# The overflow-slot bound in the flag that chooses between the compressed path and the dense path

A Trainium2 kernel in raw Bass, reviewed for correctness before it was run.

## The reference

~~~python
import numpy as np
import jax
import jax.numpy as jnp
def _softmax(x, axis=-1):
    return jax.nn.softmax(x, axis=axis)
def _gelu(x):
    return jax.nn.gelu(x, approximate=True)
def _silu(x):
    return jax.nn.silu(x)
def _sigmoid(x):
    return jax.nn.sigmoid(x)
def _layernorm(x, axis=-1, eps=1e-5):
    m = jnp.mean(x, axis=axis, keepdims=True)
    v = jnp.var(x, axis=axis, keepdims=True)
    return (x - m) / jnp.sqrt(v + eps)
def _scatter_add(tgt, idx, src, axis=0):
    return tgt.at[idx].add(src)
def _segment_sum(src, seg, n):
    return jax.ops.segment_sum(src, seg, n)
kernel_name = 'mk_adj_resnorm_d2_adj_64_948a06'
def setup_inputs(seed: int = 0):
    np.random.seed(seed)
    _w = jnp.asarray
    def _rec_inputs():
        import jax
        import jax.numpy as jnp
        _gk = jax.random.key(seed)
        x = -0.006082 + 1.001 * jax.random.normal(jax.random.fold_in(_gk, 1), (128, 128, 64), jnp.float32)
        _w = (1.0 + jnp.arange(128, dtype=jnp.float32)) ** -0.5
        _w = _w / _w.mean()
        _pij = jnp.clip(0.0625 * _w[:, None] * _w[None, :], 0.0, 1.0)
        _a = jax.random.uniform(jax.random.fold_in(_gk, 2), (128, 128, 128)) < _pij
        _a = jnp.logical_or(_a, jnp.swapaxes(_a, -1, -2))
        _a = jnp.logical_or(_a, jnp.eye(128, dtype=bool))
        _af = _a.astype(jnp.float32)
        _af = _af * jax.random.uniform(jax.random.fold_in(_gk, 3), (128, 128, 128), jnp.float32, 0.05, 4.42607)
        adj = _af
        return x, adj
    x, adj = _rec_inputs()
    def _L0_gnn_setup():
        import jax, jax.numpy as jnp
        import numpy as np
        key = jax.random.key(seed)
        ks = jax.random.split(key, 6)
        B, N, F, H, O = (2, 512, 64, 192, 64)
        x = jax.random.normal(ks[0], (B, N, F), dtype=jnp.float32)
        adj = jax.random.normal(ks[1], (B, N, N), dtype=jnp.float32)
        W1 = jax.random.normal(ks[2], (2 * F, H), dtype=jnp.float32) * (1.0 / np.sqrt(2 * F))
        b1 = jax.random.normal(ks[3], (H,), dtype=jnp.float32) * 0.02
        W2 = jax.random.normal(ks[4], (H, O), dtype=jnp.float32) * (1.0 / np.sqrt(H))
        b2 = jax.random.normal(ks[5], (O,), dtype=jnp.float32) * 0.02
        return {'x': x, 'adj': adj, 'W1': W1, 'b1': b1, 'W2': W2, 'b2': b2}
    _L0_gnn_all = _L0_gnn_setup()
    _L0_gnn_in = {k: v for k, v in _L0_gnn_all.items() if k in ('W1', 'b1', 'W2', 'b2', )}
    del _L0_gnn_all
    def _L1_gnn_setup():
        import jax, jax.numpy as jnp
        import numpy as np
        B, N, H = (4, 4096, 64)
        key = jax.random.key(seed)
        ks = jax.random.split(key, 12)
        s = 1.0 / np.sqrt(H)
        h = jax.random.normal(ks[0], (B, N, H), dtype=jnp.float32)
        A = jax.random.uniform(ks[1], (B, N, N), dtype=jnp.float32)
        W1 = jax.random.normal(ks[2], (H, H), dtype=jnp.float32) * s
        b1 = jnp.zeros((H,), dtype=jnp.float32)
        W2 = jax.random.normal(ks[3], (H, H), dtype=jnp.float32) * s
        b2 = jnp.zeros((H,), dtype=jnp.float32)
        W_ih = jax.random.normal(ks[4], (3 * H, H), dtype=jnp.float32) * s
        b_ih = jnp.zeros((3 * H,), dtype=jnp.float32)
        W_hh = jax.random.normal(ks[5], (3 * H, H), dtype=jnp.float32) * s
        b_hh = jnp.zeros((3 * H,), dtype=jnp.float32)
        return {'h': h, 'A': A, 'W1': W1, 'b1': b1, 'W2': W2, 'b2': b2, 'W_ih': W_ih, 'b_ih': b_ih, 'W_hh': W_hh, 'b_hh': b_hh}
    _L1_gnn_all = _L1_gnn_setup()
    _L1_gnn_in = {k: v for k, v in _L1_gnn_all.items() if k in ('W1', 'b1', 'W2', 'b2', 'W_ih', 'b_ih', 'W_hh', 'b_hh', )}
    del _L1_gnn_all
    return {
        "x": x,
        "adj": adj,
        "L0_gnn_W1": _L0_gnn_in["W1"],
        "L0_gnn_b1": _L0_gnn_in["b1"],
        "L0_gnn_W2": _L0_gnn_in["W2"],
        "L0_gnn_b2": _L0_gnn_in["b2"],
        "L1_gnn_W1": _L1_gnn_in["W1"],
        "L1_gnn_b1": _L1_gnn_in["b1"],
        "L1_gnn_W2": _L1_gnn_in["W2"],
        "L1_gnn_b2": _L1_gnn_in["b2"],
        "L1_gnn_W_ih": _L1_gnn_in["W_ih"],
        "L1_gnn_b_ih": _L1_gnn_in["b_ih"],
        "L1_gnn_W_hh": _L1_gnn_in["W_hh"],
        "L1_gnn_b_hh": _L1_gnn_in["b_hh"],
    }
def reference(x, adj, L0_gnn_W1, L0_gnn_b1, L0_gnn_W2, L0_gnn_b2, L1_gnn_W1, L1_gnn_b1, L1_gnn_W2, L1_gnn_b2, L1_gnn_W_ih, L1_gnn_b_ih, L1_gnn_W_hh, L1_gnn_b_hh):
    import jax
    import jax.numpy as jnp
    def _L0_gnn_ref(x, adj, W1, b1, W2, b2):
        import jax, jax.numpy as jnp
        import numpy as np
        F = x.shape[-1]
        mask = (adj > 0.0).astype(x.dtype)
        W1a, W1b = (W1[:F], W1[F:])
        xj_proj = x @ W1a
        diff = x[:, :, None, :] - x[:, None, :, :]
        h = jax.nn.relu(xj_proj[:, :, None, :] + diff @ W1b + b1)
        hm = jnp.einsum('bjkh,bjk->bjh', h, mask)
        deg = jnp.sum(mask, axis=-1)
        return hm @ W2 + deg[..., None] * b2
    def _L1_gnn_ref(h, A, W1, b1, W2, b2, W_ih, b_ih, W_hh, b_hh):
        import jax, jax.numpy as jnp
        import numpy as np
        B, N, H = (4, 4096, 64)
        m = jax.nn.relu(jnp.einsum('bnh,hk->bnk', h, W1) + b1)
        m = jax.nn.relu(jnp.einsum('bnh,hk->bnk', m, W2) + b2)
        msg = jax.nn.relu(jnp.einsum('bij,bjh->bih', A, m))
        gi = jnp.einsum('bnh,gh->bng', msg, W_ih) + b_ih
        gh = jnp.einsum('bnh,gh->bng', h, W_hh) + b_hh
        i_r, i_z, i_n = jnp.split(gi, 3, axis=-1)
        h_r, h_z, h_n = jnp.split(gh, 3, axis=-1)
        r = jax.nn.sigmoid(i_r + h_r)
        z = jax.nn.sigmoid(i_z + h_z)
        n = jnp.tanh(i_n + r * h_n)
        return (1.0 - z) * n + z * h
    x = _layernorm(x + _L0_gnn_ref(x, adj, L0_gnn_W1, L0_gnn_b1, L0_gnn_W2, L0_gnn_b2), axis=-1)
    x = _layernorm(x + _L1_gnn_ref(x, adj, L1_gnn_W1, L1_gnn_b1, L1_gnn_W2, L1_gnn_b2, L1_gnn_W_ih, L1_gnn_b_ih, L1_gnn_W_hh, L1_gnn_b_hh), axis=-1)
    return x
_drawn_inputs = setup_inputs
def setup_inputs(seed=0):
    import zlib
    import numpy as np
    out = dict(_drawn_inputs(seed))
    spreads = {'L1_gnn_b1': (0.0, 0.1),
     'L1_gnn_b2': (0.0, 0.1),
     'L1_gnn_b_ih': (0.0, 0.8),
     'L1_gnn_b_hh': (0.0, 0.8)}
    factors = {'L0_gnn_b1': 3.024}
    for name, (base, spread) in spreads.items():
        noise = np.random.default_rng([zlib.crc32(name.encode()), seed]).standard_normal(out[name].shape)
        drawn = base * np.exp(spread * noise) if base else spread * noise
        out[name] = jnp.asarray(drawn.astype(out[name].dtype))
    for name, factor in factors.items():
        out[name] = (out[name] * factor).astype(out[name].dtype)
    return out
~~~

## The kernel before

This version passed the check below.

Parts that the change does not touch are left out, as marked.

~~~python
from contextlib import ExitStack
import numpy as np
import concourse.bass as bass
from concourse import mybir
F32 = mybir.dt.float32
BF16 = mybir.dt.bfloat16
F16 = mybir.dt.float16
I32 = mybir.dt.int32
I16 = mybir.dt.int16
U16 = mybir.dt.uint16
ALU = mybir.AluOpType
ACT = mybir.ActivationFunctionType
AX = mybir.AxisListType
NB = 128
N = 128
F = 64
H = 192
GB = 8
NG = NB // GB
PG = GB // 2
NQ = NB // 4
HALF = 64
C0 = 9
C1 = 6
NV_MAX = 64
NTH = -(-(HALF - C0) // C1)
EPS = 1e-5
SCALE = 256.0
S2_MOST, S2_LEAST = 16384.0, 32.0
CN_MOST, CN_LEAST = 4.0, 1.0 / 64
B1_MOST = 128.0
NT = 4
NA = 5
RX = 3
RY = 3
CI = 0
CTR = CI + 128
CTX = CTR + 128
CTI = CTX + 128
CIO = CTI + 128
CTH = CIO + 64
CSL = CTH + NTH
CML = CSL + 3
CMR = CML + 128
CC0 = CMR + 256
CC1 = CC0 + 64
NC = CC1 + 64
ORDER = (
    ("p", "t", "rp", "t", "pd", "t", "rd", "p", "rd", "p", "rd", "p", "rd", "p", "rd", "p", "rd", "pd"),
    ("p", "t", "dp", "t", "pd", "t", "d", "pd", "d", "pd", "d", "pd", "d", "pd", "d", "pd", "d", "pd"),
)
MAIN = (
    "cb mask ct ctb cm nv nvc ss wm vl dx dy sx sy xr ln gt y wv bp gbs flag fsum "
    "rn off rt gov xov vpr nn seed gx gy sov o0 xg m1 m2 msg gate yt "
    "xh s2 q8 am ao xo vh nnc ini so sq xgc m1c m2c msc sig tanh cn "
    "ms ones ov xl db im pow gd h "
    "dc dw dg dT0 dT1 dT2 dT3 dT4 dX0 dX1 dX2 dX3 dN0 dN1 dW0 dW1 dW2 dV0 dV1 dV2 out"
).split()
DENSE = (
    "nd mk sm gx gu gn ua st o0 xg m1 m2 msg gate yt "
    "stc xr sq xgc m1c m2c msc sig tanh "
    "ln gt y pow gd h dA dT0 dX0 out"
).split()
def constants():
    c = np.zeros((128, NC), np.float32)
    i = np.arange(128)
    before = i[:, None] <= i[None, :]
    c[:, CI:CI + 128] = np.eye(128)
    c[:, CTR:CTR + 128] = (before & (i[:, None] // HALF == i[None, :] // HALF)) + 128 * np.eye(128)
    c[:, CTX:CTX + 128] = i[:, None] < i[None, :]
    c[:, CTI:CTI + 128] = before
    c[:, CIO:CIO + 64] = np.arange(64)[None, :]
    c[:, CTH:CTH + NTH] = (C0 + C1 * np.arange(NTH))[None, :]
    c[:, CSL:CSL + 3] = i[:, None] == np.arange(3)[None, :]
    c[0, CML:CML + 128] = -C1
    c[1, CML:CML + 128] = -(C0 + 128)
    c[0, CMR:CMR + 256] = np.arange(256) % NV_MAX
    c[1, CMR:CMR + 256] = 1
    c[0:64, CC0:CC0 + 64] = np.eye(64) - 1 / 64
    c[64:128, CC1:CC1 + 64] = np.eye(64) - 1 / 64
    return c
class Lane:
    def __init__(self, engine):
        self.engine = engine
        self.met = {}
    def wait_ge(self, sem, value):
        if value > self.met.get(sem.name, 0):
            self.engine.wait_ge(sem, value)
            self.met[sem.name] = value
class Banks:
    def __init__(self):
        self.gates = {6: [], 7: []}
        self.held = []
        self.turn = 0
    def spare(self, n=1):
        while len(self.held) > 2 - n:
            yield
    def take(self, n=1):
        b = min(x for x in (6, 7) if x not in self.held)
        if n == 1 and self.turn % 2 and not self.held:
            b = 7
        self.turn += 1
        self.held += range(b, b + n)
        return b, [gate for i in range(n) for gate in self.gates[b + i]]
    def give(self, b, name, value, n=1):
        for k in range(b, b + n):
            self.held.remove(k)
            self.gates[k] = [(name, value)]
def follow(order, stages):
    def do(stage, *args):
        if stage in stages:
            stages[stage](*args)
    order(do)
DW = 14
GRAPH = (0, 2, 1, 3)
DG = 2 * (2 + 12 + 1)
def build(nc, adj, adjt, xt, xn, w1, w1bt, b1, w2, b2, w1g, b1g, w2g, b2g, wih, bih, whh, bhh, cst, out):
    ctx = ExitStack()
    with ctx:
        def sb(name, shape, dt=F32):
            return ctx.enter_context(nc.sbuf_tensor(name, shape, dt))
        main = {n: ctx.enter_context(nc.semaphore(n)) for n in MAIN}
        dense = {**main, **{n: ctx.enter_context(nc.semaphore("g_" + n)) for n in DENSE}}
        cs = sb("cs", [128, NC])
        idb = sb("idb", [128, 128], BF16)
        trt = sb("trt", [128, 128], BF16)
        trx = sb("trx", [128, 128], BF16)
        tri = sb("tri", [128, 128], BF16)
        iot = sb("iot", [128, 64], BF16)
        mlr = sb("mlr", [2, 384], BF16)
        on1 = sb("on1", [128, 128], BF16)
        c7 = sb("c7", [128, 1], U16)
        wa = sb("wa", [128, 2, H])
        wuv = sb("wuv", [128, 2, H])
        wus = sb("wus", [128, H])
        wbt = sb("wbt", [128, 2, F])
        w2r = sb("w2r", [128, 3, F])
        w2c = sb("w2c", [128, 3, F])
        w2s = sb("w2s", [128, 3, F])
        b2r = sb("b2r", [128, F])
        b2c = sb("b2c", [128, F])
        wst = sb("wst", [128, 8])
        bs = sb("bs", [3, H + F])
        bs1 = sb("bs1", [128, H])
        bp = sb("bp", [3, 3, H + F], BF16)
        be = sb("be", [3, H + F])
        br = sb("br", [3, H], BF16)
        br2 = sb("br2", [3, GB, F], BF16)
        BD1 = sb("BD1", [128, 128])
        BD2 = sb("BD2", [128, 128])
        BDC = sb("BDC", [128, 128])
        BI = sb("BI", [128, 3, 128])
        BH = sb("BH", [128, 3, 128])
        gb = sb("gb", [128, 7])
        gbs = sb("gbs", [128, 2])
        AT = [sb(f"AT{i}", [128, GB, 128]) for i in range(NA)]
        XT = [sb(f"XT{i}", [128, PG, 128]) for i in range(NT)]
        XN = [sb(f"XN{i}", [128, GB, F]) for i in range(2)]
        XHL = [sb(f"XHL{i}", [128, GB, 2, F], F16) for i in range(2)]
        MT = [sb(f"MT{i}", [128, GB, 128], BF16) for i in range(2)]
        Q8 = [sb(f"Q8{i}", [128, GB, 128], BF16) for i in range(2)]
        CT = sb("CT", [128, GB, 2])
        CM = sb("CM", [128, GB, 2, NTH])
        NV = sb("NV", [128, GB, 2], BF16)
        N12 = [sb(f"N12{i}", [128, GB, 2], BF16) for i in range(2)]
        NVC = [sb(f"NVC{i}", [128, GB], BF16) for i in range(2)]
        DEG = [sb(f"DEG{i}", [128, GB]) for i in range(2)]
        VE = sb("VE", [128, NB, 2])
        S2 = sb("S2", [128, NG])
        SQ = sb("SQ", [128, GB, F])
        JK = sb("JK", [128, GB * F])
        SE = sb("SE", [128, GB, 2, 64], BF16)
        SI = [sb(f"SI{i}", [128, GB, 2, 64], BF16) for i in range(2)]
        OV = [sb(f"OV{i}", [128, GB, 2, 64], BF16) for i in range(2)]
        AM = [sb(f"AM{i}", [128, 4, 320], I16) for i in range(2)]
        WM = [sb(f"WM{i}", [128, 4, 320], U16) for i in range(2)]
        WA = [sb(f"WA{i}", [128, 4, 384], U16) for i in range(3)]
        WB = [sb(f"WB{i}", [128, 4, 256], U16) for i in range(3)]
        VN = [sb(f"VN{i}", [128, 2, 4, H], F16) for i in range(2)]
        VA = [sb(f"VA{i}", [128, 4, H], F16) for i in range(3)]
        VB = [sb(f"VB{i}", [128, 4, H], F16) for i in range(3)]
        XO = [sb(f"XO{i}", [128, 4, 128]) for i in range(2)]
        OT = [sb(f"OT{i}", [128, 4, 128]) for i in range(4)]
        NNB = [sb(f"NNB{i}", [128, 6, 128]) for i in range(2)]
        DX = [sb(f"DX{i}", [128, 4, 256], U16) for i in range(RX)]
        DY = [sb(f"DY{i}", [128, 4, 128], U16) for i in range(RY)]
        AC = [sb(f"AC{i}", [128, 3, 512]) for i in range(3)]
        SO = [sb(f"SO{i}", [128, 4, F]) for i in range(2)]
        DB = [sb(f"DB{i}", [128, GB, F]) for i in range(4)]
        XR = [sb(f"XR{i}", [128, GB, F]) for i in range(2)]
        X1 = sb("X1", [128, GB, F])
        st = sb("st", [128, 4, GB])
        XG = sb("XG", [128, PG, 128])
        M1 = sb("M1", [128, PG, 128])
        M2 = sb("M2", [128, GB, F])
        MS = sb("MS", [128, PG, 128])
        GR = sb("GR", [128, 512])
        GZ = sb("GZ", [128, 512])
        GN = sb("GN", [128, 512])
        GT = sb("GT", [128, 512])
        NF = 6
# ... lines 202 to 204 left out
        Y = sb("Y", [128, GB, F])
        YO = sb("YO", [128, GB, F])
        PS = ctx.enter_context(nc.psum_tensor("PS", [128, 8, 512], F32))
# ... lines 208 to 278 left out
        def finish(steps):
            for n, _ in enumerate(steps):
                assert n < 99, "waits for a bank that nothing gives back"
        def finish(steps):
            for n, _ in enumerate(steps):
                assert n < 99, "waits for a bank that nothing gives back"
        def main_order(do):
# ... lines 286 to 717 left out
            def norm2(g):
                ve.wait_ge(s["y"], g + 1)
                ve.wait_ge(s["out"], 16 * g)
                norm(Y[:], YO[:], 2 * g + 1)
            return {"norm1": norm1, "gt": gt, "gt_in": gt_in, "y": y, "norm2": norm2}
        def vector_main(e):
            ve, s = Lane(e), main
            def consts():
                ve.wait_ge(s["dc"], 16)
                e.tensor_copy(idb[:], cs[:, CI:CI + 128])
                e.tensor_copy(trt[:], cs[:, CTR:CTR + 128])
                e.tensor_copy(trx[:], cs[:, CTX:CTX + 128])
                e.tensor_copy(tri[:], cs[:, CTI:CTI + 128])
                e.tensor_copy(iot[:], cs[:, CIO:CIO + 64])
                e.tensor_copy(mlr[:], cs[0:2, CML:CML + 384])
                e.tensor_copy(BDC[:, 0:64], cs[:, CC0:CC0 + 64])
                e.tensor_copy(BDC[:, 64:128], cs[:, CC1:CC1 + 64]).then_inc(s["cb"], 1)
            def mask(g):
                ve.wait_ge(s[f"dT{g % NA}"], 16 * (g // NA + 1))
                ve.wait_ge(s["nn"], 4 * (g - 1))
                e.tensor_scalar(MT[g % 2][:], AT[g % NA][:], 0.0, None, ALU.is_gt).then_inc(s["mask"], 1)
            def count(g):
                i = g % 2
                ve.wait_ge(s["q8"], 2 * g + 2)
                ends = Q8[i][:].rearrange("p b (k n) -> p b k n", k=2)[:, :, :, 63]
                ve.wait_ge(s["cm"], g)
                ve.wait_ge(s["db"], g - 1)
                e.tensor_scalar(CT[:], ends, 127.5, -128.0, ALU.is_gt, ALU.mult).then_inc(s["ct"], 1)
                ve.wait_ge(s["ct"], 2 * g + 1)
                e.tensor_tensor(CT[:], CT[:], ends, ALU.add).then_inc(s["ct"], 1)
                ve.wait_ge(s["ct"], 2 * g + 2)
                e.tensor_tensor(CM[:], CT[:].unsqueeze(3).to_broadcast([128, GB, 2, NTH]),
                                cs[:, CTH:CTH + NTH].unsqueeze(1).unsqueeze(1).to_broadcast([128, GB, 2, NTH]),
                                ALU.is_gt).then_inc(s["cm"], 1)
                e.tensor_tensor(DEG[i][:], CT[:, :, 0], CT[:, :, 1], ALU.add).then_inc(s["ctb"], 1)
                ve.wait_ge(s["cm"], g + 1)
                ve.wait_ge(s["off"], g)
                with nc.allow_low_precision(reason="counts up to 10"):
                    e.tensor_reduce(NV[:], CM[:], AX.X, ALU.add).then_inc(s["nv"], 1)
                ve.wait_ge(s["nv"], g + 1)
                ve.wait_ge(s["gov"], 2 * (g - 1))
                ve.wait_ge(s["nn"], 4 * (g - 1))
                e.tensor_scalar(N12[i][:], NV[:], float(C1), None, ALU.mult)
                e.tensor_tensor(NVC[i][:], NV[:, :, 0], NV[:, :, 1], ALU.add).then_inc(s["nvc"], 1)
                ve.wait_ge(s["nvc"], 2 * g + 1)
                e.tensor_scalar(NVC[i][:], NVC[i][:], -float(C1), -2.0 * C0, ALU.mult, ALU.add).then_inc(s["nvc"], 1)
            def off(g, b, gates):
                io = iot[:].unsqueeze(1).to_broadcast([128, 2 * GB, 64])
                ve.wait_ge(s["off"], g + 1)
                ve.wait_ge(s["ov"], g)
                e.tensor_tensor(SE[:].rearrange("p b k n -> p (b k) n"), io,
                                PS[:, b, 0:2 * GB].unsqueeze(2).to_broadcast([128, 2 * GB, 64]), ALU.is_ge).then_inc(s["ss"], 1)
                ve.wait_ge(s["gov"], 2 * (g - 1))
                e.tensor_tensor(SI[g % 2][:].rearrange("p b k n -> p (b k) n"), io,
                                PS[:, b, 2 * GB:4 * GB].unsqueeze(2).to_broadcast([128, 2 * GB, 64]), ALU.is_ge)
                e.tensor_copy(VE[:, g * GB:(g + 1) * GB, :].rearrange("p b k -> p (b k)"),
                              PS[:, b, 2 * GB:4 * GB]).then_inc(s["ss"], 1)
            def words(q):
                ve.wait_ge(s["am"], q + 1)
                ve.wait_ge(s["ao"], q + 1)
                ve.wait_ge(s["ms"], 1)
                ve.wait_ge(s[f"dW{(q - 2) % 3}"], 128 * ((q - 2) // 3 + 1) if q > 1 else 0)
                e.tensor_tensor(WM[q % 2][:], c7[:].unsqueeze(2).to_broadcast([128, 4, 320]), AM[q % 2][:].bitcast(U16),
                                ALU.logical_shift_left).then_inc(s["wm"], 1)
            def v(q, k, b, gates):
                ve.wait_ge(s["vh"], 2 * q + k + 1)
                vn = VN[q % 2]
                e.tensor_tensor(vn[:, 1, 2 * k:2 * k + 2, :], PS[:, b, :].rearrange("p (j n) -> p j n", j=2)[:, :, 0:H],
                                vn[:, 0, 2 * k:2 * k + 2, :], ALU.subtract).then_inc(s["vl"], 1)
            def bits(dst, src, f):
                return e.tensor_scalar(dst, src, 14 - 2 * f, 0xC000, ALU.logical_shift_left, ALU.bitwise_and)
            def dgen_a(q, n):
                k = 9 * q + n - 1
                d = DX[k % RX]
                ve.wait_ge(s[f"dW{q % 3}"], 128 * (q // 3 + 1))
                ve.wait_ge(s["gx"], k - RX + 1)
                if n <= C1:
                    last = bits(d[:], WA[q % 3][:, :, 128:384], n - 1)
                elif n < 9:
                    last = bits(d[:, :, 0:128], WA[q % 3][:, :, 128:256], n - 1)
                else:
                    last = bits(d[:, :, 0:128], WA[q % 3][:, :, 0:128], n - 8)
                last.then_inc(s["dx"], 1)
            def taken_b(k):
                return 9 * (k // 10) + max(k % 10, 1)
            def dgen_b(q, n):
                k = 10 * q + n
                d = DY[k % RY]
                ve.wait_ge(s["gy"], taken_b(k - RY))
                if n == 0:
                    last = e.tensor_scalar(d[:].bitcast(BF16), WA[q % 3][:, :, 0:128], 28.0, 2.0, ALU.is_equal, ALU.mult)
                elif n < 9:
                    last = bits(d[:], WB[q % 3][:, :, 128:256], n - 1)
                else:
                    last = bits(d[:], WB[q % 3][:, :, 0:128], n - 8)
                last.then_inc(s["dy"], 1)
            def round_a(q, n):
                b, ac = 3 * (q % 2), AC[q % 3]
                ve.wait_ge(s["gx"], 9 * q + n)
                if n == 1:
                    ve.wait_ge(s["im"], 2 * q + 2)
                else:
                    ve.wait_ge(s["sx"], 9 * q + n - 1)
                src, dst = PS[:, b:b + 3, :], ac[:]
                if n > C1:
                    src, dst = tiles(src)[:, :, 0:128], tiles(dst)[:, :, 0:128]
                else:
                    src, dst = src.rearrange("p b n -> p (b n)"), dst.rearrange("p b n -> p (b n)")
                e.scalar_tensor_tensor(dst, src, 0.0, dst, ALU.max, ALU.add).then_inc(s["sx"], 1)
            def round_b(q, n):
                b = 3 * (q % 2)
                ve.wait_ge(s["gy"], 9 * q + n)
                if n == 1:
                    ve.wait_ge(s["sx"], 9 * q + 9)
                else:
                    ve.wait_ge(s["sy"], 9 * q + n - 1)
                dst = tiles(AC[q % 3][:])[:, :, 0:128]
                e.scalar_tensor_tensor(dst, tiles(PS[:, b:b + 3, :])[:, :, 0:128], 0.0, dst, ALU.max,
                                       ALU.add).then_inc(s["sy"], 1)
            def out0(q, b, gates):
                g, c = q // 2, slice(4 * (q % 2), 4 * (q % 2) + 4)
                ve.wait_ge(s["o0"], q + 1)
                ve.wait_ge(s["db"], g + 1)
                ve.wait_ge(s["ln"], 6 * (g - 2) + 3)
                e.tensor_tensor(XR[g % 2][:, c, :].rearrange("p b n -> p (b n)"), PS[:, b, 0:256],
                                DB[g % 4][:, c, :].rearrange("p b n -> p (b n)"), ALU.add).then_inc(s["xr"], 1)
            def fold():
                ve.wait_ge(s["dw"], 16 * DW)
                ve.wait_ge(s["ms"], 1)
                v = s["wv"]
                e.tensor_scalar(wuv[:, 1, :], wa[:, 1, :], 0.5 * SCALE, None, ALU.mult)
                e.tensor_tensor(wus[:], wa[:, 0, :], wa[:, 1, :], ALU.add)
                e.tensor_reduce(wst[:, 0:3], w2r[:], AX.X, ALU.add)
                e.tensor_reduce(wst[:, 3:4], b2r[:], AX.X, ALU.add)
                e.tensor_scalar(be[:, 0:H], bs[:, 0:H], -0.5 * SCALE, None, ALU.mult)
                e.tensor_copy(be[:, H:H + F], bs[:, H:H + F]).then_inc(v, 1)
                ve.wait_ge(v, 1)
                e.tensor_scalar(wuv[:, 0, :], wus[:], SCALE, None, ALU.mult)
                e.tensor_scalar(wus[:], wus[:], SCALE, None, ALU.mult).then_inc(s["bp"], 1)
                e.scalar_tensor_tensor(w2c[:], wst[:, 0:3].unsqueeze(2).to_broadcast([128, 3, F]), -1.0 / F, w2r[:],
                                       ALU.mult, ALU.add)
                e.scalar_tensor_tensor(b2c[:], wst[:, 3:4].to_broadcast([128, F]), -1.0 / F, b2r[:], ALU.mult, ALU.add)
                e.tensor_copy(bp[:, 0, :], be[:]).then_inc(s["bp"], 1)
                ve.wait_ge(s["bp"], 2)
                e.tensor_scalar(w2s[:], w2c[:], 1.0 / SCALE, None, ALU.mult)
                e.tensor_tensor(be[:], be[:], bp[:, 0, :], ALU.subtract).then_inc(s["bp"], 1)
                ve.wait_ge(s["bp"], 3)
                e.tensor_copy(bp[:, 1, :], be[:]).then_inc(s["bp"], 1)
                ve.wait_ge(s["bp"], 4)
                e.tensor_tensor(be[:], be[:], bp[:, 1, :], ALU.subtract).then_inc(s["bp"], 1)
                ve.wait_ge(s["bp"], 5)
                e.tensor_copy(bp[:, 2, :], be[:]).then_inc(s["bp"], 1)
                ve.wait_ge(s["bp"], 6)
                e.tensor_scalar(be[:], bp[:, 0, :], cs[0:3, CSL:CSL + 1], None, ALU.mult).then_inc(s["bp"], 1)
                ve.wait_ge(s["bp"], 7)
                e.scalar_tensor_tensor(be[:], bp[:, 1, :], cs[0:3, CSL + 1:CSL + 2], be[:], ALU.mult, ALU.add).then_inc(s["bp"], 1)
                ve.wait_ge(s["bp"], 8)
                e.scalar_tensor_tensor(be[:], bp[:, 2, :], cs[0:3, CSL + 2:CSL + 3], be[:], ALU.mult, ALU.add).then_inc(v, 1)
                ve.wait_ge(v, 2)
                e.tensor_copy(br[:], be[:, 0:H])
                e.tensor_copy(br2[:], be[:, H:H + F].unsqueeze(1).to_broadcast([3, GB, F])).then_inc(v, 1)
            def bias():
                ve.wait_ge(s["dg"], 16 * DG)
                e.tensor_tensor(gbs[:], gb[:, 0:2], gb[:, 3:5], ALU.add).then_inc(s["gbs"], 1)
            def flag(b, gates):
                ve.wait_ge(s["s2"], NG)
                ve.wait_ge(s["cn"], 2)
                ve.wait_ge(s["ss"], 2 * NG)
                e.tensor_reduce(ft[:, 0:1], VE[:].rearrange("p b k -> p (b k)"), AX.X, ALU.max)
                e.tensor_reduce(ft[:, 1:2], S2[:], AX.X, ALU.max)
                e.tensor_reduce(ft[:, 2:3], S2[:], AX.X, ALU.min)
                e.tensor_reduce(ft[:, 3:4], wst[:, 4:6], AX.X, ALU.max)
                e.tensor_reduce(ft[:, 4:5], wst[:, 4:6], AX.X, ALU.min)
                e.tensor_reduce(ft[:, 5:6], bs1[:], AX.X, ALU.max, apply_absolute_value=True).then_inc(s["flag"], 1)
                ve.wait_ge(s["flag"], 1)
                for k, (bound, op) in enumerate(((NV_MAX + 0.5, ALU.is_gt), (S2_MOST, ALU.is_gt), (S2_LEAST, ALU.is_lt),
                                                 (CN_MOST, ALU.is_gt), (CN_LEAST, ALU.is_lt), (B1_MOST, ALU.is_gt))):
                    last = e.tensor_scalar(fb[:, k:k + 1], ft[:, k:k + 1], bound, None, op)
                last.then_inc(s["flag"], 1)
                ve.wait_ge(s["fsum"], 1)
                e.tensor_copy(fi[:], PS[0:1, b, 0:1]).then_inc(s["flag"], 1)
            follow(main_order, {"consts": consts, "mask": mask, "count": count, "off": off, "words": words, "v": v,
                                "dgen_a": dgen_a, "dgen_b": dgen_b, "round_a": round_a, "round_b": round_b, "out0": out0,
                                "fold": fold, "bias": bias, "flag": flag, **vector_layer1(e, ve, s)})
        def vector_dense(e):
            ve, s = Lane(e), dense
            def mask(g):
                ve.wait_ge(s["dA"], 16)
                e.tensor_scalar(AT[1][:], AT[1][:], 0.0, None, ALU.is_gt).then_inc(s["mk"], 1)
                ve.wait_ge(s["mk"], 1)
                e.tensor_reduce(DEG[0][:], AT[1][:], AX.X, ALU.add).then_inc(s["nd"], 1)
            def source(p, m):
                a, r, b = m // 32 % 2, m % 32, 2 * (m % 2)
                t = AC[1][:].rearrange("p b n -> p (b n)")[:, 0:4 * H].rearrange("p (d n) -> p d n", d=4)
                part = AC[2][:, 2, 0:H]
                total = AC[2][:, a, 0:H]
                ve.wait_ge(s["ua"], p + 1)
                ve.wait_ge(s["gn"], m + 1)
                ve.wait_ge(s["sm"], 4 * m)
                src = PS[:, b:b + 2, :].rearrange("p b (s n) -> p (b s) n", s=2)[:, :, 0:H]
                e.scalar_tensor_tensor(t, src, -2.0, AC[0][:, a:a + 1, 0:H].to_broadcast([128, 4, H]), ALU.mult,
                                       ALU.add).then_inc(s["sm"], 1)
                ve.wait_ge(s["sm"], 4 * m + 1)
                e.scalar_tensor_tensor(t, t, 0.0, AT[1][:, 2 * p + a, 4 * r:4 * r + 4].unsqueeze(2).to_broadcast([128, 4, H]),
                                       ALU.max, ALU.mult).then_inc(s["sm"], 1)
                ve.wait_ge(s["sm"], 4 * m + 2)
                e.tensor_reduce(part, t.rearrange("p d n -> p n d"), AX.X, ALU.add).then_inc(s["sm"], 1)
                ve.wait_ge(s["sm"], 4 * m + 3)
                if r == 0:
                    ve.wait_ge(s["st"], p)
                    e.tensor_copy(total, part).then_inc(s["sm"], 1)
                else:
                    e.tensor_tensor(total, total, part, ALU.add).then_inc(s["sm"], 1)
            def out0(p, b, gates):
                ve.wait_ge(s["o0"], p + 1)
                ve.wait_ge(s["nd"], 1)
                for c in range(2):
                    k = 2 * p + c
                    last = e.scalar_tensor_tensor(XR[0][:, k, :], b2c[:], DEG[0][:, k:k + 1], PS[:, b, 64 * c:64 * c + 64],
                                                  ALU.mult, ALU.add)
                last.then_inc(s["gx"], 1)
            follow(dense_order, {"mask": mask, "source": source, "out0": out0, **vector_layer1(e, ve, s)})
        def scalar_layer1(e, ac, s):
            def norm1(g):
                ac.wait_ge(s["xr"], 2 * g + 2)
                ac.wait_ge(s["ln"], 6 * g - 2)
                e.activation(SQ[:], XR[g % 2][:], ACT.Square).then_inc(s["sq"], 1)
            def xg(g, b, gates):
                ac.wait_ge(s["xg"], g + 1)
                ac.wait_ge(s["h"], g)
                e.activation(XGf, PS[:, b, :], ACT.Copy).then_inc(s["xgc"], 1)
            def m1(g, b, gates):
                ac.wait_ge(s["m1"], g + 1)
                ac.wait_ge(s["dg"], 16 * DG)
                e.activation(M1[:].rearrange("p k n -> p (k n)"), PS[:, b, :], ACT.Relu, bias=gb[:, 6:7]).then_inc(s["m1c"], 1)
            def m2(g, b, gates):
                ac.wait_ge(s["m2"], g + 1)
                e.activation(M2[:].rearrange("p b n -> p (b n)"), PS[:, b, :], ACT.Relu).then_inc(s["m2c"], 1)
            def msg(g, b, gates):
                ac.wait_ge(s["msg"], g + 1)
                e.activation(MSf, PS[:, b, :], ACT.Relu).then_inc(s["msc"], 1)
            def gate_i(g, k, b, gates):
                ac.wait_ge(s["gate"], 4 * g + k + 1)
                ac.wait_ge(s["gbs"], 1)
                dst = GZ if k else GR
                e.activation(dst[:], PS[:, b, :], ACT.Sigmoid, bias=gbs[:, k:k + 1]).then_inc(s["sig"], 1)
            def tanh(g):
                ac.wait_ge(s["gt"], 2 * g + 2)
                e.activation(GN[:], GT[:], ACT.Tanh, bias=gb[:, 2:3]).then_inc(s["tanh"], 1)
            def norm2(g):
                ac.wait_ge(s["y"], g + 1)
                ac.wait_ge(s["ln"], 6 * g + 1)
                e.activation(SQ[:], Y[:], ACT.Square).then_inc(s["sq"], 1)
            return {"norm1": norm1, "xg": xg, "m1": m1, "m2": m2, "msg": msg, "gate_i": gate_i, "tanh": tanh, "norm2": norm2}
        def scalar_main(e):
            ac, s = Lane(e), main
            def rank_n(q, b, gates):
                g, c = q // 2, 4 * (q % 2)
                ac.wait_ge(s["rn"], q + 1)
                ac.wait_ge(s["gov"], 2 * (g - 1))
                e.activation(Q8[g % 2][:, c:c + 4, :].rearrange("p b n -> p (b n)"), PS[:, b, :], ACT.Copy).then_inc(s["q8"], 1)
            def split_x(g):
                ac.wait_ge(s[f"dN{g % 2}"], 16 * (g // 2 + 1))
                ac.wait_ge(s["xov"], 2 * (g - 1))
                e.activation(XHL[g % 2][:, :, 0, :], XN[g % 2][:], ACT.Copy).then_inc(s["xh"], 1)
                ac.wait_ge(s["s2"], g)
                ac.wait_ge(s["cn"], 2 if g else 0)
                e.activation(JK[:], XN[g % 2][:].rearrange("p b n -> p (b n)"), ACT.Square,
                             accum_out=S2[:, g:g + 1]).then_inc(s["s2"], 1)
            def rank_t(q, b, gates):
                am = AM[q % 2]
                src = PS[:, b, :].rearrange("p (i n) -> p i n", i=4)
                ac.wait_ge(s["rt"], q + 1)
                ac.wait_ge(s["wm"], q - 1)
                e.activation(am[:, :, 128:256], src, ACT.Copy, scale=2.0, bias=-258.0)
                e.activation(am[:, :, 0:128], src, ACT.Copy, scale=2.0, bias=-272.0).then_inc(s["am"], 1)
            def rank_ov(q, b, gates):
                ac.wait_ge(s["gov"], q + 1)
                e.activation(AM[q % 2][:, :, 256:320], PS[:, b, 0:256].rearrange("p (i n) -> p i n", i=4), ACT.Copy,
                             scale=2.0, bias=-2.0)
                ac.wait_ge(s["o0"], q - 3)
                e.activation(OT[q % 4][:].rearrange("p i n -> p (i n)"), PS[:, b, 256:512].bitcast(BF16),
                             ACT.Copy).then_inc(s["ao"], 1)
            def x_ov(q, b, gates):
                ac.wait_ge(s["xov"], q + 1)
                ac.wait_ge(s["seed"], q - 1)
                e.activation(XO[q % 2][:].rearrange("p i n -> p (i n)"), PS[:, b, :], ACT.Copy).then_inc(s["xo"], 1)
            def v(q, k, b, gates):
                ac.wait_ge(s["vpr"], 2 * q + k + 1)
                ac.wait_ge(s[f"dV{(q - 2) % 3}"], 64 * ((q - 2) // 3 + 1) if q > 1 else 0)
                e.activation(VN[q % 2][:, 0, 2 * k:2 * k + 2, :], PS[:, b, :].rearrange("p (a n) -> p a n", a=2)[:, :, 0:H],
                             ACT.Copy).then_inc(s["vh"], 1)
            def surplus(q, k, b, gates):
                ac.wait_ge(s["nn"], 2 * q + k + 1)
                ac.wait_ge(s["im"], 2 * (q - 1))
                if k == 0:
                    dst, src = NNB[q % 2][:, 0:4, :], PS[:, b, :]
                else:
                    dst, src = NNB[q % 2][:, 4:6, :], PS[:, b, 0:256]
                e.activation(dst.rearrange("p i n -> p (i n)"), src, ACT.Copy).then_inc(s["nnc"], 1)
            def seeds(q):
                b = 3 * (q % 2)
                ac.wait_ge(s["seed"], q + 1)
                ac.wait_ge(s["o0"], q - 2)
                ac.wait_ge(s["sov"], q - 2)
                e.activation(tiles(AC[q % 3][:])[:, :, 0:128], tiles(PS[:, b:b + 3, :])[:, :, 0:128], ACT.Relu).then_inc(s["ini"], 1)
            def s_ov(q, b, gates):
                ac.wait_ge(s["sov"], q + 1)
                ac.wait_ge(s["o0"], q - 1)
                e.activation(SO[q % 2][:].rearrange("p i n -> p (i n)"), PS[:, b, 0:256], ACT.Copy).then_inc(s["so"], 1)
            def fold():
                ac.wait_ge(s["dw"], 16 * DW)
                ac.wait_ge(s["s2"], 1)
                for k in range(2):
                    ac.wait_ge(s["cn"], k)
                    e.activation(JK[:, 0:F], wbt[:, k, :], ACT.Square, accum_out=wst[:, 4 + k:5 + k]).then_inc(s["cn"], 1)
            follow(main_order, {"rank_n": rank_n, "split_x": split_x, "rank_t": rank_t, "rank_ov": rank_ov, "x_ov": x_ov,
                                "v": v, "surplus": surplus, "seeds": seeds, "s_ov": s_ov, "fold": fold,
                                **scalar_layer1(e, ac, s)})
        def scalar_dense(e):
            ac, s = Lane(e), {**dense, "xr": dense["gx"]}
            def products(p, gates):
                ac.wait_ge(s["gu"], p + 1)
                ac.wait_ge(s["sm"], 256 * p)
                e.activation(AC[0][:, 0:2, 0:2 * H], PS[:, 6:8, 0:2 * H], ACT.Copy).then_inc(s["ua"], 1)
            def stp(p, b, gates):
                ac.wait_ge(s["st"], p + 1)
                ac.wait_ge(s["o0"], p)
                e.activation(NNB[0][:, 0:2, :].rearrange("p i n -> p (i n)"), PS[:, b, 0:256], ACT.Copy)
                e.activation(NNB[0][0:64, 2:4, :].rearrange("p i n -> p (i n)"), PS[0:64, b, 256:512], ACT.Copy).then_inc(s["stc"], 1)
            follow(dense_order, {"products": products, "stp": stp, **scalar_layer1(e, ac, s)})
        def gpsimd_layer1(e, po, s):
            def norm(q):
                po.wait_ge(s["ms"], 1)
                po.wait_ge(s["ln"], 3 * q + 2)
                e.tensor_tensor(st[:, 2, :], st[:, 2, :], st[:, 3, :], ALU.pow).then_inc(s["pow"], 1)
            def norm1(g):
                norm(2 * g)
            def gd(g):
                po.wait_ge(s["tanh"], g + 1)
                e.tensor_tensor(GT[:], XGf, GN[:], ALU.subtract).then_inc(s["gd"], 1)
                po.wait_ge(s["gd"], 2 * g + 1)
                po.wait_ge(s["sig"], 2 * g + 2)
                e.tensor_tensor(GT[:], GT[:], GZ[:], ALU.mult).then_inc(s["gd"], 1)
            def h(g):
                po.wait_ge(s["gd"], 2 * g + 2)
                e.tensor_tensor(GT[:], GT[:], GN[:], ALU.add).then_inc(s["h"], 1)
            def norm2(g):
                norm(2 * g + 1)
            return {"norm1": norm1, "gd": gd, "h": h, "norm2": norm2}
        def gpsimd_main(e):
# ... lines 1069 to 1194 left out
def kernel(x, adj, L0_gnn_W1, L0_gnn_b1, L0_gnn_W2, L0_gnn_b2, L1_gnn_W1, L1_gnn_b1, L1_gnn_W2, L1_gnn_b2,
# ... lines 1196 to 1224 left out
    for name, a in arrays.items():
        a = np.ascontiguousarray(a)
        feeds[f"in_{name}"] = a
        args.append(nc.dram_tensor(f"in_{name}", a.shape, mybir.dt.from_np(a.dtype), kind="ExternalInput").ap())
    out = nc.dram_tensor("out_0", (N, NB, F), F32, kind="ExternalOutput").ap()
# ... lines 1230 to 1235 left out
~~~

## The change

The compressed path stores long adjacency rows in extra slots, and `flag` checks that their number and several magnitudes stay within the range that path can represent. The change gives the slot count its own bound, `NV_T = 10`, separate from the physical capacity `NV_MAX = 64`. Inputs with more overflow slots than that are handed to the dense path. That path evaluates the first layer pair by pair for groups of eight graphs, then runs the same second layer and normalisations.

~~~diff
--- before.py
+++ after.py
@@ -22,8 +22,9 @@
 HALF = 64
 C0 = 9
 C1 = 6
 NV_MAX = 64
+NV_T = 10
 NTH = -(-(HALF - C0) // C1)
 EPS = 1e-5
 SCALE = 256.0
 S2_MOST, S2_LEAST = 16384.0, 32.0
@@ -889,9 +890,9 @@
                 e.tensor_reduce(ft[:, 3:4], wst[:, 4:6], AX.X, ALU.max)
                 e.tensor_reduce(ft[:, 4:5], wst[:, 4:6], AX.X, ALU.min)
                 e.tensor_reduce(ft[:, 5:6], bs1[:], AX.X, ALU.max, apply_absolute_value=True).then_inc(s["flag"], 1)
                 ve.wait_ge(s["flag"], 1)
-                for k, (bound, op) in enumerate(((NV_MAX + 0.5, ALU.is_gt), (S2_MOST, ALU.is_gt), (S2_LEAST, ALU.is_lt),
+                for k, (bound, op) in enumerate(((NV_T + 0.5, ALU.is_gt), (S2_MOST, ALU.is_gt), (S2_LEAST, ALU.is_lt),
                                                  (CN_MOST, ALU.is_gt), (CN_LEAST, ALU.is_lt), (B1_MOST, ALU.is_gt))):
                     last = e.tensor_scalar(fb[:, k:k + 1], ft[:, k:k + 1], bound, None, op)
                 last.then_inc(s["flag"], 1)
                 ve.wait_ge(s["fsum"], 1)
~~~

## The check

The check is the build for the chip, then a run in the instruction-level simulator with its race detector on. The run must end, and the outputs must be finite and agree with the reference within bounds. The ways it can end:

A. it passes
B. a data race: two accesses to the same memory (SBUF, PSUM or DRAM) that nothing orders, a PSUM bank conflict among them
C. a semaphore race: a wait that different increments can meet, or an increment or clear that is not ordered with a wait and can change what the wait sees
D. deadlock or hang: instructions wait on each other for ever, whether the build finds the cycle, the simulator stops, or the run times out
E. NaN or inf turns up in an output or on the way
F. wrong values: finite, but they differ from the reference by more than the check allows
G. a read of memory that was never written or still holds another tile's data, or an access out of bounds
H. the build refuses the kernel: no space, an operand or instruction that the hardware rules do not allow, or a check of the builder such as low-precision accumulation
I. the chip stops the program with an error

## The review, before the run

**What the edit does.** `NV_MAX` is still used in `constants`; only the first compare in `flag` moves. The constant 10.5 is legal, and the `flag` semaphore counts do not change. No compressed-path instruction moves.

**Does the branch change?** `VE` holds the inclusive running sum of `NV` over 128 rows, per graph and half. A row contributes one slot for each threshold 9, 15, 21, … that its half-degree exceeds.
- Row 0 has an edge probability of about 2.28/sqrt(1+j) in each direction. That gives about 70 neighbours in all, so about 5 slots in a half of average density.
- The next rows add roughly 4, 3, 2 and 2, so a total runs to dozens.
- Every input therefore exceeds 10.5, and `fi` becomes nonzero.
- A bound of 64 appears tuned to let these totals through, so the dense code probably runs here for the first time under this check. If the old bound was already exceeded, nothing changes.

**Dense path, closed by visible lines.**
- `source`: each of the four vector steps waits for the previous one, through `4 * m + 1`, `+ 2` and `+ 3`. The next trip waits for `4 * m`, so 64 trips give 256 per pair. This matches `ac.wait_ge(s["sm"], 256 * p)` in `products`.
- The `total` row is reused only after `ve.wait_ge(s["st"], p)`.
- `stp` rewrites `NNB[0]` only after `ac.wait_ge(s["o0"], p)`.
- Numerics: `wuv[:, 1]` carries 0.5·SCALE, and `-2.0` restores minus one times SCALE. `w2s` divides SCALE out, and `b2c` times `DEG` matches the reference up to centring.
- Operands: each vector instruction has at most one PSUM tensor input. `t` uses 768 of the 1536 elements in `AC[1]`.

**Dense path, not closed: `XR[0]` between VectorE and ScalarE.** `out0(p)` writes graphs `2 * p` and `2 * p + 1`, then issues `last.then_inc(s["gx"], 1)`. Eight graphs need four pairs, so `gx` must reach 4 before `XR[0]` is complete.

ScalarE uses the shared `norm1` with `{**dense, "xr": dense["gx"]}`. Its wait is `ac.wait_ge(s["xr"], 2 * g + 2)`. The dense buffers (`XR[0]`, `DEG[0]`) and the constant waits imply g = 0, so the wait is for 2. That number suits the compressed path, where `out0(q)` covers four graphs and increments twice per group. Here 2 means only graphs 0–3 are ready.

Nothing else holds ScalarE. The other wait in `norm1` is `6 * g - 2`, which is negative. The stage before it is `stp(3)`, whose `stc` increment should be what allows the last `o0` matmul. `out0(3)` waits for that matmul with `ve.wait_ge(s["o0"], p + 1)`. ScalarE is therefore free to issue `e.activation(SQ[:], XR[g % 2][:], ACT.Square)` over all eight graphs while VectorE has yet to write graphs 6 and 7. The read and the write have no order. Graphs 6 and 7 would also get a variance from old contents, but the race detector should speak first.

`g_xr` cannot rescue this, because the dictionary replaces it for ScalarE. The compressed path is unaffected: its `xr` really counts two per group.

**Other suspicions.** The dense TensorE and DMA streams, the clearing of `g_` semaphores between groups and the branch itself are not shown. Waits such as `ve.wait_ge(s["dA"], 16)` need a correct reset on every trip. About 16,000 vector instructions make the run longer but not endless. NaN is unlikely, since `XR[0]` already holds finite data from the compressed path.

**Least trusted place:** the wait for 2 on `gx` in ScalarE's `norm1` when it runs in the dense path.

A 0.19, B 0.59, C 0.05, D 0.06, E 0.01, F 0.07, G 0.02, H 0.005, I 0.005

Forecast: B

## The result

The version failed with a data race.

~~~text
RaceCondition: Single-core race (core 0)
WRITE(XR0) without proper synchronization with prior op READ(XR0) which is Activation instruction #575, but this WRITE is only synchronized with Activation instructions through #574.
Prior Instruction I-21344 : ACT Activation wait:S[g_gx]>=2 out=[dt.float32@SQ_set:[[512, 128], [1, 512]]] in=[dt.float32@XR0_set:[[512, 128], [1, 512]], 0, 1, 0] func=ActivationFunctionType.Square  update:S[g_sq]++1
Current Instruction I-21291 : DVE TensorScalarPtr wait:S[g_o0]>=4 out=[dt.float32@XR0_set+384:[[512, 128], [1, 64]]] in=[dt.float32@b2c_set:[[64, 128], [1, 64]], dt.float32@DEG0_set+6:[[8, 128], [1, 1]], dt.float32@PS_set+3584:[[4096, 128], [1, 64]]] op0=AluOpType.mult reverse0=False op1=AluOpType.add reverse1=False apply_transpose=False is_tensor_scalar_addr=False is_scalar_tensor_tensor=True is_tensor_tensor_scan=False negate_second_output=False 
~~~

## The repair

A later version passed the same check. Against the failing version:

~~~diff
--- before.py
+++ after.py
@@ -17,19 +17,18 @@
 H = 192
 GB = 8
 NG = NB // GB
 PG = GB // 2
 NQ = NB // 4
 HALF = 64
 C0 = 9
 C1 = 6
 NV_MAX = 64
-NV_T = 10
 NTH = -(-(HALF - C0) // C1)
 EPS = 1e-5
 SCALE = 256.0
 S2_MOST, S2_LEAST = 16384.0, 32.0
 CN_MOST, CN_LEAST = 4.0, 1.0 / 64
 B1_MOST = 128.0
 NT = 4
 NA = 5
 RX = 3
@@ -885,19 +884,19 @@
                 ve.wait_ge(s["cn"], 2)
                 ve.wait_ge(s["ss"], 2 * NG)
                 e.tensor_reduce(ft[:, 0:1], VE[:].rearrange("p b k -> p (b k)"), AX.X, ALU.max)
                 e.tensor_reduce(ft[:, 1:2], S2[:], AX.X, ALU.max)
                 e.tensor_reduce(ft[:, 2:3], S2[:], AX.X, ALU.min)
                 e.tensor_reduce(ft[:, 3:4], wst[:, 4:6], AX.X, ALU.max)
                 e.tensor_reduce(ft[:, 4:5], wst[:, 4:6], AX.X, ALU.min)
                 e.tensor_reduce(ft[:, 5:6], bs1[:], AX.X, ALU.max, apply_absolute_value=True).then_inc(s["flag"], 1)
                 ve.wait_ge(s["flag"], 1)
-                for k, (bound, op) in enumerate(((NV_T + 0.5, ALU.is_gt), (S2_MOST, ALU.is_gt), (S2_LEAST, ALU.is_lt),
+                for k, (bound, op) in enumerate(((NV_MAX + 0.5, ALU.is_gt), (S2_MOST, ALU.is_gt), (S2_LEAST, ALU.is_lt),
                                                  (CN_MOST, ALU.is_gt), (CN_LEAST, ALU.is_lt), (B1_MOST, ALU.is_gt))):
                     last = e.tensor_scalar(fb[:, k:k + 1], ft[:, k:k + 1], bound, None, op)
                 last.then_inc(s["flag"], 1)
                 ve.wait_ge(s["fsum"], 1)
                 e.tensor_copy(fi[:], PS[0:1, b, 0:1]).then_inc(s["flag"], 1)
             follow(main_order, {"consts": consts, "mask": mask, "count": count, "off": off, "words": words, "v": v,
                                 "dgen_a": dgen_a, "dgen_b": dgen_b, "round_a": round_a, "round_b": round_b, "out0": out0,
                                 "fold": fold, "bias": bias, "flag": flag, **vector_layer1(e, ve, s)})
         def vector_dense(e):
@@ -932,21 +931,21 @@
             def out0(p, b, gates):
                 ve.wait_ge(s["o0"], p + 1)
                 ve.wait_ge(s["nd"], 1)
                 for c in range(2):
                     k = 2 * p + c
                     last = e.scalar_tensor_tensor(XR[0][:, k, :], b2c[:], DEG[0][:, k:k + 1], PS[:, b, 64 * c:64 * c + 64],
                                                   ALU.mult, ALU.add)
                 last.then_inc(s["gx"], 1)
             follow(dense_order, {"mask": mask, "source": source, "out0": out0, **vector_layer1(e, ve, s)})
-        def scalar_layer1(e, ac, s):
+        def scalar_layer1(e, ac, s, parts):
             def norm1(g):
-                ac.wait_ge(s["xr"], 2 * g + 2)
+                ac.wait_ge(s["xr"], parts * (g + 1))
                 ac.wait_ge(s["ln"], 6 * g - 2)
                 e.activation(SQ[:], XR[g % 2][:], ACT.Square).then_inc(s["sq"], 1)
             def xg(g, b, gates):
                 ac.wait_ge(s["xg"], g + 1)
                 ac.wait_ge(s["h"], g)
                 e.activation(XGf, PS[:, b, :], ACT.Copy).then_inc(s["xgc"], 1)
             def m1(g, b, gates):
                 ac.wait_ge(s["m1"], g + 1)
                 ac.wait_ge(s["dg"], 16 * DG)
@@ -1028,31 +1027,31 @@
                 e.activation(SO[q % 2][:].rearrange("p i n -> p (i n)"), PS[:, b, 0:256], ACT.Copy).then_inc(s["so"], 1)
             def fold():
                 ac.wait_ge(s["dw"], 16 * DW)
                 ac.wait_ge(s["s2"], 1)
                 for k in range(2):
                     ac.wait_ge(s["cn"], k)
                     e.activation(JK[:, 0:F], wbt[:, k, :], ACT.Square, accum_out=wst[:, 4 + k:5 + k]).then_inc(s["cn"], 1)
             follow(main_order, {"rank_n": rank_n, "split_x": split_x, "rank_t": rank_t, "rank_ov": rank_ov, "x_ov": x_ov,
                                 "v": v, "surplus": surplus, "seeds": seeds, "s_ov": s_ov, "fold": fold,
-                                **scalar_layer1(e, ac, s)})
+                                **scalar_layer1(e, ac, s, 2)})
         def scalar_dense(e):
             ac, s = Lane(e), {**dense, "xr": dense["gx"]}
             def products(p, gates):
                 ac.wait_ge(s["gu"], p + 1)
                 ac.wait_ge(s["sm"], 256 * p)
                 e.activation(AC[0][:, 0:2, 0:2 * H], PS[:, 6:8, 0:2 * H], ACT.Copy).then_inc(s["ua"], 1)
             def stp(p, b, gates):
                 ac.wait_ge(s["st"], p + 1)
                 ac.wait_ge(s["o0"], p)
                 e.activation(NNB[0][:, 0:2, :].rearrange("p i n -> p (i n)"), PS[:, b, 0:256], ACT.Copy)
                 e.activation(NNB[0][0:64, 2:4, :].rearrange("p i n -> p (i n)"), PS[0:64, b, 256:512], ACT.Copy).then_inc(s["stc"], 1)
-            follow(dense_order, {"products": products, "stp": stp, **scalar_layer1(e, ac, s)})
+            follow(dense_order, {"products": products, "stp": stp, **scalar_layer1(e, ac, s, PG)})
         def gpsimd_layer1(e, po, s):
             def norm(q):
                 po.wait_ge(s["ms"], 1)
                 po.wait_ge(s["ln"], 3 * q + 2)
                 e.tensor_tensor(st[:, 2, :], st[:, 2, :], st[:, 3, :], ALU.pow).then_inc(s["pow"], 1)
             def norm1(g):
                 norm(2 * g)
             def gd(g):
                 po.wait_ge(s["tanh"], g + 1)
~~~

## Which parts matter

Each of these was run through the same check:

- only the part of the repair at lines 894 to 894 (from `for k, (bound, op) in enumerate(((NV_T + 0.5, ALU.is_gt), (S2_MOST, AL`) of the failing version: passed the check

## Why

**The fault.** ScalarE's `norm1` is shared by both paths and waits with `ac.wait_ge(s["xr"], 2 * g + 2)`. In the compressed path `out0(q)` writes four graphs of `XR`, so two increments make a group of eight. In the dense path `scalar_dense` replaces that semaphore by `{**dense, "xr": dense["gx"]}`. There `out0(p)` writes only two graphs, `k = 2 * p + c`, and then issues `last.then_inc(s["gx"], 1)`. Eight graphs need four increments, yet ScalarE waits for two.

**How the message arises.** The prior instruction is a `Square` that waits for `S[g_gx]>=2`. That is `2 * g + 2` with g = 0. It reads all 512 columns of `XR0`.

The current instruction waits for `S[g_o0]>=4`, so p = 3. It writes `XR0_set+384` with `DEG0_set+6`. Since 384 / 64 = 6, this is k = 6, c = 0, the first write of the last pair.

The `Square` is Activation #575. The write is ordered only after Activations through #574. This fits the chain from `stp(3)` through TensorE to `o0`, although the TensorE code is left out. Nothing orders the write against the `Square`. The simulator ran the read first, so graphs 6 and 7 entered `SQ` from old contents.

Graphs 4 and 5 are also outside the two increments, but no complaint names them. Their write comes earlier in VectorE's order, so another chain probably ordered it.

**What the edit did.** The short wait was already in the version that passed. The edit lowers the first bound from 64.5 to 10.5. The `g_` names in the message show that dense instructions ran in the failing version. Restoring line 894 alone passes, with the short wait still in place. The plain reading is that these inputs have an overflow maximum above 10 and not above 64, and that the restored bound keeps them on the compressed path. The maximum itself is not printed, and the branch code is left out.

**The repair.**
- `NV_MAX + 0.5` at line 894 is by itself enough to pass the check. It restores the dispatch but does not cure the race. An input that trips the flag would still enter the dense path with the short wait.
- The `parts` change cures the wait. `parts * (g + 1)` with `PG` = 4 waits for 4, which in the code shown only `out0(3)` reaches. With 2 it equals the old `2 * g + 2`, so the compressed path is unchanged. The longer wait should not deadlock: by the order that the message suggests, ScalarE has issued `stp(3)` before it, and the waits printed in `out0(3)` do not need `norm1`.
- Deleting `NV_T` only removes a name that is no longer used.

**Not settled.** The `parts` change with `NV_T` still in force is not run. The full repair passed, but presumably without entering the dense path. No printed run shows the corrected dense path ending, free of other races, or giving values within bounds.

## On a chip

The fault can appear whenever the dense path is taken: the Trainium skill's "Trainium Architecture — The Big Picture" says that engines synchronise only through semaphores and that unsynchronised access to the same memory is a real hazard. By the code, ScalarE can square `XR[0]` before VectorE writes graphs 6 and 7, and when it does, their variance would come from old data and the output would be wrong, with nothing in the code shown to report it; whether the read comes first depends on timing, and no chip run is shown.

## The review in hindsight

The forecast was right, and it named the exact wait. The first deciding step was to treat the lowered bound as a change of branch: it estimated dozens of overflow slots and concluded that the dense code probably runs here "for the first time under this check". The second was to count increments per path: "Eight graphs need four pairs, so `gx` must reach 4", set against the dictionary that feeds `gx` into a wait written for two increments per group.

It also looked for another ordering, through `ln` and through `stp(3)`, and found none that covers `out0(3)`. The message confirms this, naming k = 6 and `S[g_gx]>=2`. It left graphs 4 and 5 open between "only graphs 0–3 are ready" and "graphs 6 and 7"; this did not affect the verdict.

## What to carry to other kernels

When a threshold that selects between code paths moves, review the path that inputs will newly reach as if it were new code, because an earlier pass may never have run it. Where a helper is shared by two paths and a semaphore is substituted, recount how much data one increment stands for on each path and compare that with the wait. A passing run after the threshold is restored does not show that the other path is sound.
